# Rescheduling of the background fp32-to-bf16 weight conversion over two token blocks, with its waits and weight sources

A Trainium2 kernel in raw Bass for eight cores, reviewed for correctness before it was run.

## The reference

~~~python
import numpy as np
import jax
import jax.numpy as jnp
def _softmax(x, axis=-1):
    return jax.nn.softmax(x, axis=axis)
def _gelu(x):
    return jax.nn.gelu(x, approximate=True)
def _silu(x):
    return jax.nn.silu(x)
def _sigmoid(x):
    return jax.nn.sigmoid(x)
def _layernorm(x, axis=-1, eps=1e-5):
    m = jnp.mean(x, axis=axis, keepdims=True)
    v = jnp.var(x, axis=axis, keepdims=True)
    return (x - m) / jnp.sqrt(v + eps)
def _scatter_add(tgt, idx, src, axis=0):
    return tgt.at[idx].add(src)
def _segment_sum(src, seg, n):
    return jax.ops.segment_sum(src, seg, n)
kernel_name = 'mk_sandwich_d1_jaxref_4096_1839da'
def setup_inputs(seed: int = 0):
    np.random.seed(seed)
    _w = jnp.asarray
    def _L0_attn_setup():
        import math
        import jax, jax.numpy as jnp
        import numpy as np
        NUM_HEADS = 32
        HIDDEN = 4096
        HEAD_DIM = HIDDEN // NUM_HEADS
        NEG_INF = -1e+30
        def _alibi_slopes(n: int) -> jnp.ndarray:
            cp2 = 2 ** math.floor(math.log2(n))
            base = 2.0 ** (-2.0 ** (-(math.log2(cp2) - 3)))
            slopes = base ** np.arange(1, cp2 + 1, dtype=np.float64)
            if cp2 != n:
                extra_base = 2.0 ** (-2.0 ** (-(math.log2(2 * cp2) - 3)))
                rem = min(cp2, n - cp2)
                extra = extra_base ** np.arange(1, 1 + 2 * rem, 2, dtype=np.float64)
                slopes = np.concatenate([slopes, extra])
            return jnp.asarray(slopes, dtype=jnp.float32)
        key = jax.random.key(seed)
        k1, k2, k3 = jax.random.split(key, 3)
        B, S = (2, 2048)
        hidden_states = jax.random.normal(k1, (B, S, HIDDEN), dtype=jnp.float32)
        Wqkv = jax.random.normal(k2, (HIDDEN, NUM_HEADS * HEAD_DIM + 2 * HEAD_DIM), dtype=jnp.float32) * 0.02
        Wo = jax.random.normal(k3, (HIDDEN, HIDDEN), dtype=jnp.float32) * 0.02
        return {'hidden_states': hidden_states, 'Wqkv': Wqkv, 'Wo': Wo}
    _L0_attn_in = _L0_attn_setup()
    def _L0_ffn_setup():
        import jax, jax.numpy as jnp
        import numpy as np
        import math
        D = 4096
        TOKENS = (4, 2048)
        P = 0.8
        def conn_dense(kernel, x):
            w = jnp.where(kernel, jnp.asarray(1.0, x.dtype), jnp.asarray(-1.0, x.dtype))
            return x @ w
        def ei_dense(x, kernel, scale, p):
            in_dim = x.shape[-1]
            ne = round(in_dim * p)
            x_exc = x[..., :ne]
            x_inh = x[..., ne:]
            xx = jnp.concatenate([x_exc, -p / (1.0 - p) * x_inh], axis=-1)
            return scale * conn_dense(kernel, xx)
        key = jax.random.key(seed)
        ks = jax.random.split(key, 4)
        x = jax.random.normal(ks[0], (*TOKENS, D), dtype=jnp.float32)
        k0 = jax.random.bernoulli(ks[1], 0.5, (D, D))
        k1 = jax.random.bernoulli(ks[2], 0.5, (D, D))
        k2 = jax.random.bernoulli(ks[3], 0.5, (D, D))
        s = jnp.asarray(1.0 / math.sqrt(D), dtype=jnp.float32)
        return {'x': x, 'k0': k0, 's0': s, 'k1': k1, 's1': s, 'k2': k2, 's2': s}
    _L0_ffn_in = _L0_ffn_setup()
    _d = {
        "L0_attn_hidden_states": _L0_attn_in["hidden_states"],
        "L0_attn_Wqkv": _L0_attn_in["Wqkv"],
        "L0_attn_Wo": _L0_attn_in["Wo"],
        "L0_ffn_k0": _L0_ffn_in["k0"],
        "L0_ffn_s0": _L0_ffn_in["s0"],
        "L0_ffn_k1": _L0_ffn_in["k1"],
        "L0_ffn_s1": _L0_ffn_in["s1"],
        "L0_ffn_k2": _L0_ffn_in["k2"],
        "L0_ffn_s2": _L0_ffn_in["s2"],
    }
    _x0 = _d["L0_attn_hidden_states"]
    _d["L0_attn_hidden_states"] = jax.random.normal(jax.random.fold_in(jax.random.key(seed), 1), (8, 2048, 4096), dtype=_x0.dtype)
    del _x0
    return _d
def reference(L0_attn_hidden_states, L0_attn_Wqkv, L0_attn_Wo, L0_ffn_k0, L0_ffn_s0, L0_ffn_k1, L0_ffn_s1, L0_ffn_k2, L0_ffn_s2):
    def _L0_attn_ref(hidden_states, Wqkv, Wo):
        import math
        import jax, jax.numpy as jnp
        import numpy as np
        NUM_HEADS = 32
        HIDDEN = 4096
        HEAD_DIM = HIDDEN // NUM_HEADS
        NEG_INF = -1e+30
        def _alibi_slopes(n: int) -> jnp.ndarray:
            cp2 = 2 ** math.floor(math.log2(n))
            base = 2.0 ** (-2.0 ** (-(math.log2(cp2) - 3)))
            slopes = base ** np.arange(1, cp2 + 1, dtype=np.float64)
            if cp2 != n:
                extra_base = 2.0 ** (-2.0 ** (-(math.log2(2 * cp2) - 3)))
                rem = min(cp2, n - cp2)
                extra = extra_base ** np.arange(1, 1 + 2 * rem, 2, dtype=np.float64)
                slopes = np.concatenate([slopes, extra])
            return jnp.asarray(slopes, dtype=jnp.float32)
        B, S, H = hidden_states.shape
        nH, d = (NUM_HEADS, HEAD_DIM)
        scale = d ** (-0.5)
        qkv = hidden_states @ Wqkv
        q = qkv[..., :nH * d].reshape(B, S, nH, d)
        k = qkv[..., nH * d:nH * d + d]
        v = qkv[..., nH * d + d:]
        scores = jnp.einsum('bqhd,bkd->bhqk', q, k) * scale
        pos_q = jnp.arange(S)[:, None]
        pos_k = jnp.arange(S)[None, :]
        slopes = _alibi_slopes(nH)
        alibi = slopes[:, None, None] * (pos_k - pos_q).astype(jnp.float32)
        causal = pos_k <= pos_q
        scores = jnp.where(causal[None, None], scores + alibi[None], NEG_INF)
        probs = jax.nn.softmax(scores, axis=-1)
        attn = jnp.einsum('bhqk,bkd->bqhd', probs, v).reshape(B, S, H)
        return attn @ Wo
    def _L0_ffn_ref(x, k0, s0, k1, s1, k2, s2):
        import jax, jax.numpy as jnp
        import numpy as np
        import math
        D = 4096
        TOKENS = (4, 2048)
        P = 0.8
        def conn_dense(kernel, x):
            w = jnp.where(kernel, jnp.asarray(1.0, x.dtype), jnp.asarray(-1.0, x.dtype))
            return x @ w
        def ei_dense(x, kernel, scale, p):
            in_dim = x.shape[-1]
            ne = round(in_dim * p)
            x_exc = x[..., :ne]
            x_inh = x[..., ne:]
            xx = jnp.concatenate([x_exc, -p / (1.0 - p) * x_inh], axis=-1)
            return scale * conn_dense(kernel, xx)
        h = s0 * conn_dense(k0, x)
        h = jax.nn.relu(h) * 2.0
        h = ei_dense(h, k1, s1, P)
        h = jax.nn.relu(h) * 2.0
        return ei_dense(h, k2, s2, P)
    x = L0_attn_hidden_states
    x = x + _layernorm(_L0_attn_ref(_layernorm(x, axis=-1), L0_attn_Wqkv, L0_attn_Wo), axis=-1)
    x = x + _layernorm(_L0_ffn_ref(_layernorm(x, axis=-1), L0_ffn_k0, L0_ffn_s0, L0_ffn_k1, L0_ffn_s1, L0_ffn_k2, L0_ffn_s2), axis=-1)
    return x
~~~

## The kernel before

This version passed the check below.

Parts that the change does not touch are left out, as marked.

~~~python
import functools
import math
import contextlib
import numpy as np
import ml_dtypes
import concourse.bass as bass
import concourse.mybir as mybir
from concourse.bass_utils import run_bass_kernel_spmd
F32 = mybir.dt.float32
BF16 = mybir.dt.bfloat16
U8 = mybir.dt.uint8
AF = mybir.ActivationFunctionType
ALU = mybir.AluOpType
D = 4096
S = 2048
NH = 32
HD = 128
NE = 3277
TB = 512
NB = 4
EPS = 1e-5
SCALE = float(np.float32(HD ** -0.5))
NEG = -1e30
EI = -4.0
NS = 4
S0, S1 = 2, 3
PV0 = 4
VW = 132
# ... lines 29 to 32 left out
SLOPES = _slopes()
# ... lines 34 to 41 left out
def _subtiles(h, qq, kt):
    qs = max(0, kt * 128 - qq * 512)
    T = _tier(h)
# ... lines 45 to 65 left out
EB_COLS, EB_TAB = _plan_ebias()
ORDER = [("qkv", 0), ("wo", 0),
         ("qkv", 1), ("f1", 0), ("f2", 0), ("f3", 0), ("wo", 1),
         ("qkv", 2), ("f1", 1), ("f2", 1), ("f3", 1), ("wo", 2),
         ("qkv", 3), ("f1", 2), ("f2", 2), ("wo", 3), ("f3", 2),
         ("f1", 3), ("f2", 3), ("f3a", 3), ("f3b", 3)]
LN_AT = {("wo", 0): [(0, 1)], ("qkv", 1): [(1, 0)], ("wo", 1): [(0, 2)],
         ("qkv", 2): [(1, 1)], ("wo", 2): [(0, 3)], ("qkv", 3): [(1, 2)],
         ("f3", 2): [(1, 3)]}
LN2_AT = {("wo", 1): 0, ("wo", 2): 1, ("f1", 3): 2}
ATT_AT = {("f1", 0): 1, ("f1", 1): 2, ("f1", 2): 3}
QKV_ORDER = [32, 33] + list(range(32))
NTILES = {"qkv": 34, "wo": 32, "f1": 32, "f2": 32, "f3": 32, "f3a": 32, "f3b": 32}
LAYER = {"f1": 0, "f2": 1, "f3": 2, "f3a": 2, "f3b": 2}
ROWS = {"f3a": (0, 1), "f3b": (2, 3)}
def rows_of(stage):
    return ROWS.get(stage[0], (0, 1, 2, 3))
BASE, AFFB, EVAB, EVDB = {}, {}, {}, {}
_n = _a = _ea = _ed = 0
for _st in ORDER:
    BASE[_st], AFFB[_st], EVAB[_st], EVDB[_st] = _n, _a, _ea, _ed
    _n += NTILES[_st[0]]
    _a += 32 if _st[0] in LAYER else 0
    if _st[0] == "qkv":
        _ea += 34
    elif _st[0] not in ("f1", "f2"):
        _ea += 8 * len(rows_of(_st))
    _ed += 32 if _st[0] in ("f1", "f2") else 0
NT_ALL = _n
LNI = {(0, 0): 0}
for _st in ORDER:
    for _l in LN_AT.get(_st, []):
        LNI[_l] = len(LNI)
XUSE = []
for _st in ORDER:
    for _k, _i in LN_AT.get(_st, []):
        XUSE += [(_k, _i, tl) for tl in range(4)]
    if _st in LN2_AT:
        XUSE += [(2, LN2_AT[_st], tl) for tl in range(4)]
XI = {use: n for n, use in enumerate(XUSE)}
N1 = {use: n for n, use in enumerate([x for x in XUSE if x[0] == 1])}
N2 = {use: n for n, use in enumerate([x for x in XUSE if x[0] == 2])}
RQ = {}
for _tl in range(4):
    RQ["x", 0, 0, _tl] = len(RQ)
for _st in ORDER:
    if _st[0] == "qkv" and _st[1] > 0:
        RQ["y", _st[1] - 1] = len(RQ)
    if _st == ("f3", 2):
        RQ["y", 3] = len(RQ)
    if _st in LN2_AT:
        RQ["f", LN2_AT[_st]] = len(RQ)
    for _k, _i in LN_AT.get(_st, []):
        for _tl in range(4):
            RQ["x", _k, _i, _tl] = len(RQ)
RQ["f", 3, 0] = len(RQ)
RQ["f", 3, 1] = len(RQ)
def att_steps(i):
    return [(h, kt) for h in range(NH) for kt in range(4 * i + 4)]
def step_weight(i, h, kt):
    qs, wd, subs = _subtiles(h, i, kt)
    return max(wd + 140 * len(subs), 652)
@functools.lru_cache(None)
def att_due(i):
    steps, turn, move = {}, {}, {}
    n = len(att_steps(i))
    cost = [step_weight(i, h, kt) for h, kt in att_steps(i)] + [652, 652]
    for j in range(n + 2):
        if i == 0:
            at = 16 * (4 + j // 4) + 4 * (j % 4) + 1
        else:
            at = 1002 * sum(cost[:j]) // sum(cost)
        steps.setdefault((at // 16, at % 16), []).append(j)
        h = head_end(i, j - 2)
        if h is not None:
            m = at + 4
            while m % 16 not in (6, 7, 8, 9):
                m += 1
            turn.setdefault((m // 16, m % 16), []).append(h)
            move.setdefault((m // 16, m % 16 + 2), []).append(h)
    return steps, turn, move
def head_end(i, j):
    steps = att_steps(i)
    if 0 <= j < len(steps) and steps[j][1] == 4 * i + 3:
        return steps[j][0]
    return None
LATE0 = {123: (29, 0), 127: (30, 1), 130: (31, T0)}
NO_ATT = ({}, {}, {})
ATT_BASE = {}
_j = 0
for _i in range(4):
    ATT_BASE[_i] = _j
    _j += len(att_steps(_i))
def diag_count(i):
    return sum(NH * 4 for _ in range(i))
def t_slots(stage):
    if stage in LN2_AT:
        return [5 + 4 * tl for tl in range(4)], [3 + 4 * tl for tl in range(4)]
    if stage[0] == "qkv" and stage[1] > 1:
        return [9 + 6 * tl for tl in range(4)], [7 + 6 * tl for tl in range(4)]
    return [6 + 6 * tl for tl in range(4)], [4 + 6 * tl for tl in range(4)]
def build_program():
    nc = bass.Bass("TRN2", target_bir_lowering=False)
    x_h = nc.dram_tensor("x", [S, D], F32, kind="ExternalInput").ap()
    wq_h = nc.dram_tensor("wq", [34, 128, D], F32, kind="ExternalInput").ap()
    wo_h = nc.dram_tensor("wo", [32, 128, D], F32, kind="ExternalInput").ap()
    k_h = [nc.dram_tensor(f"k{n}", [32, 128, D], U8, kind="ExternalInput").ap()
           for n in range(3)]
    sv_h = nc.dram_tensor("svals", [1, 4], F32, kind="ExternalInput").ap()
    id_h = nc.dram_tensor("ident", [128, 128], BF16, kind="ExternalInput").ap()
    onr_h = nc.dram_tensor("onesrow", [1, 128], F32, kind="ExternalInput").ap()
    tri_h = nc.dram_tensor("tri", [128, 128], F32, kind="ExternalInput").ap()
    cs_h = nc.dram_tensor("cs", [128, 1], F32, kind="ExternalInput").ap()
    eb_h = nc.dram_tensor("ebias", [128, EB_TAB.shape[1]], F32,
                          kind="ExternalInput").ap()
    x1_h = nc.dram_tensor("x1sp", [S, D], F32, kind="Internal").ap()
    wqb_h = nc.dram_tensor("wqb", [34, 128, D], BF16, kind="Internal").ap()
    wob_h = nc.dram_tensor("wob", [32, 128, D], BF16, kind="Internal").ap()
    out_h = nc.dram_tensor("out", [S, D], F32, kind="ExternalOutput").ap()
    ctx = contextlib.ExitStack()
    def sbt(name, shape, dt):
        return ctx.enter_context(nc.sbuf_tensor(name, shape, dt))
    Xb = sbt("Xb", [128, 32 * TB], BF16)
    Qb = sbt("Qb", [128, 32 * TB], BF16)
    Ub = sbt("Ub", [128, 32 * TB], BF16)
    Vx = sbt("Vx", [128, 32 * TB], BF16)
    KT = sbt("KT", [128, S], BF16)
    Vb = sbt("Vb", [128, 16, VW], BF16)
    wst = sbt("wst", [128, NS, D], BF16)
    xf = sbt("xf", [128, D], F32)
    zn = sbt("zn", [128, D], BF16)
    PT = sbt("PT", [128, 4, TB], BF16)
    At = sbt("At", [128, 2, 4, 128], BF16)
    rc = sbt("rc", [128, 4], F32)
    eb = sbt("eb_sb", [128, EB_TAB.shape[1]], F32)
    idt = sbt("idt", [128, 128], BF16)
    onr = sbt("onr", [1, 128], F32)
    tri = sbt("tri_sb", [128, 128], F32)
    cs = sbt("cs_sb", [128, 1], F32)
    sv1 = sbt("sv1", [1, 4], F32)
    svec = sbt("svec", [128, 12], F32)
    cst = sbt("cst", [128, 2], F32)
    bnx = sbt("bnx", [128, 2, 8, 6], F32)
    mvx = sbt("mvx", [128, 2, 2], F32)
    lnx = sbt("lnx", [128, 2, 4], F32)
    rsx = sbt("rsx", [128, 2], F32)
    bny = sbt("bny", [128, 4, 8, 6], F32)
    mvy = sbt("mvy", [128, 4, 2], F32)
    rsy = sbt("rsy", [128, 4], F32)
    c1 = sbt("c1", [128, 4, 4], F32)
    bnf = sbt("bnf", [128, 4, 8, 6], F32)
    mvf = sbt("mvf", [128, 4, 2], F32)
    rsf = sbt("rsf", [128, 4], F32)
    cc = sbt("cc", [128, 4], F32)
    cm = sbt("cm", [128, 4], F32)
    pb = [ctx.enter_context(nc.psum_tensor(f"pb{n}", [128, 512], F32))
          for n in range(8)]
    pt = {n: pb[n].ap().bitcast(BF16).rearrange("p (c n) -> p c n", n=128)
          for n in (0, 1, T0, T0 + 1)}
    def sem(name):
        return ctx.enter_context(nc.semaphore(name))
    sCon = sem("sCon")
    sIni = sem("sIni")
    sSv = sem("sSv")
    sX0 = [sem(f"sX0_{n}") for n in range(4)]
    sX3 = [sem(f"sX3_{n}") for n in range(4)]
    sR3 = sem("sR3")
    sO3 = sem("sO3")
    sOUT3 = sem("sOUT3")
    sW = [sem(f"sW{n}") for n in range(NS)]
    sCvt = sem("sCvt")
    sAff = sem("sAff")
    sTile = sem("sTile")
    sEvA = sem("sEvA")
    sEvD = sem("sEvD")
    sST = sem("sST")
    sMSK = sem("sMSK")
    sEXP = sem("sEXP")
    sPV = sem("sPV")
    sNM = sem("sNM")
    sAT = sem("sAT")
    sATe = sem("sATe")
    sMv = sem("sMv")
    sRs = sem("sRs")
    sZN = sem("sZN")
    sTr = sem("sTr")
    sTev = sem("sTev")
    sXL = [sem("sXL0"), sem("sXL1")]
    sX1 = sem("sX1")
    sX1S = [sem("sX1S0"), sem("sX1S1")]
    sO2 = sem("sO2")
    sOUT = [sem("sOUT0"), sem("sOUT1")]
    def fm(buf, c):
        return buf[:, c * TB:(c + 1) * TB]
    def tm(buf, tl, lo, hi):
        return buf[:, tl * D + lo:tl * D + hi]
    def t_dst(buf, r, tl):
        return buf[:, :].rearrange("p (c n) -> p c n", n=TB)[
            :, r * 8:r * 8 + 8, tl * 128:(tl + 1) * 128]
    def rows32(lo, hi, tl):
        half = (lo, hi)[tl // 2].ap().bitcast(F32)
        return half[:, (tl % 2) * D:(tl % 2 + 1) * D]
    LN_DST = {0: Vx, 1: Xb}
    def ln_dst(kind, i):
        return Qb if (kind, i) == (1, 3) else LN_DST[kind]
    class Once:
        def __init__(self, e):
            self.e = e
            self.seen = {}
        def wait_ge(self, s, v):
            if v > self.seen.get(id(s), 0):
                self.seen[id(s)] = v
                self.e.wait_ge(s, v)
    with ctx:
        with nc.Block() as blk:
            @blk.gpsimd
            def _(gp):
                ncvt = nf = 0
                for stage in ORDER:
                    kind, i = stage
                    if stage == ("wo", 1):
                        gp.wait_ge(sCvt, 16 * 66)
                    for p in range(NTILES[kind]):
                        n = BASE[stage] + p
                        if kind == "qkv":
                            src = (wq_h if i < 2 else wqb_h)[QKV_ORDER[p]]
                        elif kind == "wo":
                            src = (wo_h if i < 1 else wob_h)[p]
                        else:
                            src = k_h[LAYER[kind]][p]
                        if n in (0, 2):
                            gp.wait_ge(sX0[n + 1], 32)
                        if n >= NS:
                            gp.wait_ge(sTile, n - NS + 1)
                        gp.dma_start(out=wst[:, n % NS, :], in_=src
                                     ).then_inc(sW[n % NS], 16)
                        if kind in LAYER and i == 0:
                            nf += 1
                            if ncvt < nf * 66 // 96:
                                if ncvt < 32:
                                    gp.dma_start(out=wob_h[ncvt], in_=wo_h[ncvt]
                                                 ).then_inc(sCvt, 16)
                                else:
                                    gp.dma_start(out=wqb_h[ncvt - 32],
                                                 in_=wq_h[ncvt - 32]
                                                 ).then_inc(sCvt, 16)
                                ncvt += 1
                gp.wait_ge(sOUT[0], 16 * len(N2))
                gp.wait_ge(sOUT[1], 16 * len(N2))
                gp.wait_ge(sOUT3, 16 * 8)
            @blk.sync
            def _(sy):
                for tl in range(4):
                    for hf in range(2):
                        sy.dma_start(out=rows32(Ub, Xb, tl)[:, hf * 2048:(hf + 1) * 2048],
                                     in_=x_h[tl * 128:(tl + 1) * 128,
                                             hf * 2048:(hf + 1) * 2048]
                                     ).then_inc(sX0[tl], 16)
                    if tl == 0:
                        for dst, src in ((idt[:], id_h), (onr[:], onr_h), (sv1[:], sv_h),
                                         (tri[:], tri_h), (cs[:], cs_h), (eb[:], eb_h)):
                            sy.dma_start(out=dst, in_=src).then_inc(sCon, 16)
                sy.wait_ge(sTile, 8)
                for u, use in enumerate(XUSE):
                    kind, i, tl = use
                    row = i * TB + tl * 128
                    src = x1_h if kind == 2 else x_h
                    for hf in range(2):
                        if u > 0:
                            pk, pi, ptl = XUSE[u - 1]
                            if pk < 2:
                                sy.wait_ge(sZN, 4 * LNI[pk, pi] + ptl + 1)
                            if pk == 1:
                                sy.wait_ge(sX1S[hf], 16 * (N1[XUSE[u - 1]] + 1))
                            if pk == 2:
                                sy.wait_ge(sOUT[hf], 16 * (N2[XUSE[u - 1]] + 1))
                        sy.dma_start(out=xf[:, hf * 2048:(hf + 1) * 2048],
                                     in_=src[row:row + 128,
                                             hf * 2048:(hf + 1) * 2048]
                                     ).then_inc(sXL[hf], 16)
                    for hf in range(2):
                        if kind == 1:
                            sy.wait_ge(sX1, 2 * N1[use] + hf + 1)
                            sy.dma_start(out=x1_h[row:row + 128,
                                                  hf * 2048:(hf + 1) * 2048],
                                         in_=xf[:, hf * 2048:(hf + 1) * 2048]
                                         ).then_inc(sX1S[hf], 16)
                        if kind == 2:
                            sy.wait_ge(sO2, 2 * N2[use] + hf + 1)
                            sy.dma_start(out=out_h[row:row + 128,
                                                   hf * 2048:(hf + 1) * 2048],
                                         in_=xf[:, hf * 2048:(hf + 1) * 2048]
                                         ).then_inc(sOUT[hf], 16)
                for tl in range(4):
                    sy.wait_ge(sTile, BASE[("f1", "f2")[tl // 2], 3] + 32)
                    for hf in range(2):
                        if tl == 0:
                            sy.wait_ge(sX1S[hf], 16 * len(N1))
                        row = 3 * TB + tl * 128
                        sy.dma_start(out=rows32(Qb, Ub, tl)[:, hf * 2048:(hf + 1) * 2048],
                                     in_=x1_h[row:row + 128, hf * 2048:(hf + 1) * 2048]
                                     ).then_inc(sX3[tl], 16)
                for tl in range(4):
                    for hf in range(2):
                        row = 3 * TB + tl * 128
                        sy.wait_ge(sO3, 2 * tl + hf + 1)
                        sy.dma_start(out=out_h[row:row + 128, hf * 2048:(hf + 1) * 2048],
                                     in_=rows32(Qb, Ub, tl)[:, hf * 2048:(hf + 1) * 2048]
                                     ).then_inc(sOUT3, 16)
            @blk.tensor
            def _(t):
                tw = Once(t)
                free = {}
                def bank(b):
                    if b in free:
                        tw.wait_ge(*free[b])
                    return pb[b]
                def weight(stage, p):
                    n = BASE[stage] + p
                    if stage[0] in LAYER:
                        tw.wait_ge(sAff, AFFB[stage] + p + 1)
                    else:
                        tw.wait_ge(sW[n % NS], 16 * (n // NS + 1))
                    return wst[:, n % NS, :]
                def pv(i, j):
                    h, kt = att_steps(i)[j]
                    qs, wd, _ = _subtiles(h, i, kt)
                    g = ATT_BASE[i] + j
                    hh = i * NH + h
                    tw.wait_ge(sEXP, g + 1)
                    for q in range(qs // 128, 4):
                        if kt == 0:
                            bank(PV0 + q)
                        m = t.matmul(pb[PV0 + q][:, 0:129],
                                     PT[:, g % 4, q * 128 - qs:q * 128 - qs + 128],
                                     Vb[:, kt, 0:129],
                                     start=(kt == 0), stop=(kt == 4 * i + q))
                        if kt == 4 * i + q:
                            free[PV0 + q] = (sNM, 4 * hh + q + 1)
                    m.then_inc(sPV, 1)
                def att_transpose(i, h, b):
                    hh = i * NH + h
                    tw.wait_ge(sNM, 4 * hh + 4)
                    bank(b)
                    for q in range(4):
                        m = t.transpose(pt[b][:, q, :], At[:, hh % 2, q, :], idt[:])
                    m.then_inc(sAT, 1)
                    free[b] = (sATe, hh + 1)
                def att(i, j):
                    if j >= 2:
                        pv(i, j - 2)
                    steps = att_steps(i)
                    if j >= len(steps):
                        return
                    h, kt = steps[j]
                    qs, wd, _ = _subtiles(h, i, kt)
                    g = ATT_BASE[i] + j
                    tw.wait_ge(sEvA, EVAB["qkv", i] + 2 + h + 1)
                    bank(S0 + g % 2)
                    t.matmul(pb[S0 + g % 2][:, 0:wd],
                             KT[:, kt * 128:(kt + 1) * 128],
                             Qb[:, h * TB + qs:(h + 1) * TB],
                             start=True, stop=True).then_inc(sST, 1)
                    free[S0 + g % 2] = (sEXP, g + 1)
                def transposes(kind, i, tl, r):
                    L = 4 * LNI[kind, i] + tl
                    rows = tm(Qb, tl, 0, D) if L < 4 else zn[:, :]
                    tw.wait_ge(sZN, L + 1)
                    b = T0 + r % 2
                    bank(b)
                    for c in range(8):
                        m = t.transpose(pt[b][:, c, :],
                                        rows[:, (r * 8 + c) * 128:
                                             (r * 8 + c + 1) * 128], idt[:])
                    m.then_inc(sTr, 1)
                    free[b] = (sTev, 4 * L + r + 1)
                def beside(stage, p, r):
                    for kind, i in LN_AT.get(stage, []):
                        for tl, slot in enumerate(t_slots(stage)[0]):
                            if slot == p:
                                transposes(kind, i, tl, r)
                def first_kv(tl):
                    tw.wait_ge(sTev, 4 * tl + 4)
                    for p in range(2):
                        w = weight(("qkv", 0), p)
                        for c in range(32):
                            xs = Vx[:, c * TB + tl * 128:c * TB + tl * 128 + 128]
                            wc = w[:, c * 128:(c + 1) * 128]
                            m = t.matmul(pb[p][:, tl * 128:(tl + 1) * 128],
                                         wc if p == 0 else xs, xs if p == 0 else wc,
                                         start=(c == 0), stop=(c == 31))
                        if tl == 3:
                            m.then_inc(sTile, 1)
                            free[p] = (sEvA, p + 1)
                def feature_major(stage, src, due, ai, off, fo):
                    kind, i = stage
                    for p in range(2 if stage == ("qkv", 0) else 0, NTILES[kind]):
                        w = weight(stage, p)
                        b = (BASE[stage] + p) % 2
                        bank(b)
                        if fo == 33 and p == 1:
                            for tl in range(4):
                                for c in range(32):
                                    m = t.matmul(
                                        pb[b][:, tl * 128:(tl + 1) * 128],
                                        src[:, c * TB + tl * 128:
                                            c * TB + tl * 128 + 128],
                                        w[:, c * 128:(c + 1) * 128],
                                        start=(c == 0), stop=(c == 31))
                                beside(stage, p, tl)
                            m.then_inc(sTile, 1)
                        else:
                            for c in range(32):
                                if kind == "f2" and p == 0 and c >= 29:
                                    tw.wait_ge(sEvD, EVDB["f1", i] + c + 1)
                                m = t.matmul(pb[b][:, :],
                                             w[:, c * 128:(c + 1) * 128],
                                             fm(src, c),
                                             start=(c == 0), stop=(c == 31))
                                if c == 31:
                                    m.then_inc(sTile, 1)
                                if c % 8 == 7:
                                    beside(stage, p, c // 8)
                                if c % 2 == 1:
                                    for j in due[0].get((off + p, c // 2), []):
                                        att(ai, j)
                                    for h in due[1].get((off + p, c // 2), []):
                                        att_transpose(ai, h, 1 - b)
                        if kind == "qkv":
                            free[b] = (sEvA, EVAB[stage] + p + 1)
                        else:
                            free[b] = (sEvD, EVDB[stage] + p + 1)
                def token_major(stage, src):
                    kind, i = stage
                    rows = rows_of(stage)
                    for s in range(8):
                        for g in range(4):
                            p = 4 * s + g
                            w = weight(stage, p)
# ... lines 505 to 509 left out
                            for ri, tl in enumerate(rows):
# ... lines 511 to 513 left out
                                for ii in range(8):
                                    c = g * 8 + ii
                                    m = t.matmul(
                                        pb[b][:, :],
                                        src[:, c * TB + tl * 128:
                                            c * TB + tl * 128 + 128],
                                        w[:, ii * 512:(ii + 1) * 512],
# ... lines 521 to 525 left out
                                beside(stage, p, tl)
                            if stage == ("wo", 0) and p == 0:
                                att_transpose(0, *LATE0[130])
                t.wait_ge(sCon, 6 * 16)
# ... lines 530 to 539 left out
                for stage in ORDER:
                    kind, i = stage
                    if kind == "qkv":
                        tw.wait_ge(sTev, 16 * (LNI[0, i] + 1))
                        feature_major(stage, Vx, att_due(0) if i == 0 else NO_ATT, 0, 0, 33)
# ... lines 545 to 561 left out
            def _(v):
# ... lines 563 to 567 left out
                def affine_to(kidx):
                    while done["aff"] < kidx:
                        a = done["aff"]
                        st = [x for x in ORDER if x[0] in LAYER
                              and AFFB[x] <= a < AFFB[x] + 32][0]
                        n = BASE[st] + a - AFFB[st]
                        vw.wait_ge(sW[n % NS], 16 * (n // NS + 1))
# ... lines 575 to 578 left out
                def row_stats(use):
                    kind, i, tl = use
                    L = 4 * LNI[kind, i] + tl
# ... lines 582 to 588 left out
                def normalise(use):
                    kind, i, tl = use
                    L = 4 * LNI[kind, i] + tl
# ... lines 592 to 661 left out
                def att_mask(i, j):
# ... lines 663 to 671 left out
                    if j >= 2:
                        h, kt = steps[j - 2]
                        q = kt - 4 * i
                        hh = i * NH + h
                        if q == 0 and hh >= 2:
                            vw.wait_ge(sAT, hh - 1)
                        if q >= 0:
# ... lines 679 to 689 left out
                def hidden(stage, dst, p):
# ... lines 691 to 705 left out
                    m.then_inc(sEvD, 1)
                def slice_stats(stage, s, src, st):
                    rows = rows_of(stage)
                    for ri, tl in enumerate(rows):
                        vw.wait_ge(sEvA, EVAB[stage] + len(rows) * s + ri + 1)
                        v.bn_stats(st[:, tl, s, :], tm(src, tl, s * 512, (s + 1) * 512))
                def whole_stats(st, mv, rows):
                    v.drain()
# ... lines 714 to 731 left out
                for stage in ORDER:
                    kind, i = stage
                    if kind == "qkv":
                        if i == 0:
                            due = att_due(0)
# ... lines 737 to 751 left out
                    elif kind in ("f1", "f2"):
# ... lines 753 to 760 left out
                        for p in range(32):
# ... lines 762 to 767 left out
                            hidden(stage, dst, p)
                            if p >= 2 and p % 3 == 0:
                                next(side, None)
                        for _ in side:
                            pass
                    else:
                        src, st, mv = (Ub, bny, mvy) if kind == "wo" else (Xb, bnf, mvf)
                        sides = [ln0(li) if k == 0 else ln1(li)
                                 for k, li in LN_AT.get(stage, [])]
# ... lines 777 to 783 left out
                        for s in range(8):
                            for g in range(4):
                                if kind != "wo":
                                    affine_to(AFFB[stage] + min(4 * s + g + 3, ahead))
                                if g == 1 and s > 0:
                                    slice_stats(stage, s - 1, src, st)
                                p = 4 * s + g
                                if kind == "f3" and not (
                                        p < 24 and p % 6 in (2, 3, 5)):
                                    continue
                                if kind == "f3b" and p % 4:
                                    continue
                                for side in sides:
# ... lines 797 to 800 left out
                        else:
                            for side in sides:
                                for _ in side:
                                    pass
                        slice_stats(stage, 7, src, st)
                        whole_stats(st, mv, rows_of(stage))
                for _ in last_residual((2, 3)):
                    pass
            @blk.scalar
            def _(s):
# ... lines 811 to 819 left out
                def rstd_row(kind, i, tl):
                    L = 4 * LNI[kind, i] + tl
                    rstd(("x", kind, i, tl), mvx[:, L % 2, 1:2],
                         rsx[:, L % 2:L % 2 + 1])
                def t_evac(kind, i, tl):
                    L = 4 * LNI[kind, i] + tl
# ... lines 826 to 863 left out
                for stage in ORDER:
                    kind, i = stage
                    if kind == "qkv":
                        due = att_due(0) if i == 0 else NO_ATT
                        for p in range(34):
# ... lines 869 to 884 left out
                            m.then_inc(sEvA, 1)
                            if i > 0 and p == (3 if i > 1 else 0):
                                rstd(("y", i - 1), mvy[:, :, 1], rsy[:, :])
                        if i == 0:
# ... lines 889 to 902 left out
                    else:
                        dst = Ub if kind == "wo" else Xb
                        rows = rows_of(stage)
                        for sl in range(8):
                            for g in range(4):
                                p = 4 * sl + g
                                beside(stage, p)
                                if g == 3:
                                    sw.wait_ge(sTile, BASE[stage] + p + 1)
                                    for ri, tl in enumerate(rows):
# ... lines 913 to 922 left out
                                        m.then_inc(sEvA, 1)
                                if p == 0 and stage in LN2_AT:
                                    rstd(("f", LN2_AT[stage]), mvf[:, :, 1], rsf[:, :])
                                if p == 0 and kind == "f3b":
                                    rstd(("f", 3, 0), mvf[:, 0:2, 1], rsf[:, 0:2])
                                if kind == "f3b" and p in (8, 12, 16, 20):
                                    add_constant((p - 8) // 4)
                                if p == 0 and stage == ("f3", 2):
                                    rstd(("y", 3), mvy[:, :, 1], rsy[:, :])
                rstd(("f", 3, 1), mvf[:, 2:4, 1], rsf[:, 2:4])
# ... lines 933 to 944 left out
def _by_features(w):
    nf = w.shape[1] // 128
    return np.ascontiguousarray(
        w.reshape(32, 128, nf, 128).transpose(2, 1, 0, 3)).reshape(nf, 128, D)
def _by_slices(w):
    return np.ascontiguousarray(
# ... lines 951 to 973 left out
~~~

## The change

The kernel copies the attention weights once into bf16 DRAM buffers (`wob_h`, `wqb_h`) so that later token blocks load half the bytes. The change spreads those 66 conversion DMAs over the FFN stages of blocks 0 and 1, where all of them used to fall in block 0, easing DMA pressure there. The wait before `("wo", 1)` is reduced to the 32 output-projection tiles it needs, and the wait for all 66 moves to `("qkv", 3)`. `("qkv", 2)` therefore loads from the fp32 `wq_h`, because its bf16 copy is not complete yet.

~~~diff
--- before.py
+++ after.py
@@ -283,13 +283,15 @@
                 ncvt = nf = 0
                 for stage in ORDER:
                     kind, i = stage
                     if stage == ("wo", 1):
+                        gp.wait_ge(sCvt, 16 * 32)
+                    if stage == ("qkv", 3):
                         gp.wait_ge(sCvt, 16 * 66)
                     for p in range(NTILES[kind]):
                         n = BASE[stage] + p
                         if kind == "qkv":
-                            src = (wq_h if i < 2 else wqb_h)[QKV_ORDER[p]]
+                            src = (wq_h if i < 3 else wqb_h)[QKV_ORDER[p]]
                         elif kind == "wo":
                             src = (wo_h if i < 1 else wob_h)[p]
                         else:
                             src = k_h[LAYER[kind]][p]
@@ -298,11 +300,11 @@
                         if n >= NS:
                             gp.wait_ge(sTile, n - NS + 1)
                         gp.dma_start(out=wst[:, n % NS, :], in_=src
                                      ).then_inc(sW[n % NS], 16)
-                        if kind in LAYER and i == 0:
+                        if kind in LAYER and i < 2:
                             nf += 1
-                            if ncvt < nf * 66 // 96:
+                            if ncvt < nf * 66 // 190:
                                 if ncvt < 32:
                                     gp.dma_start(out=wob_h[ncvt], in_=wo_h[ncvt]
                                                  ).then_inc(sCvt, 16)
                                 else:
~~~

## The check

The check is the build for the chip, then a run in the instruction-level simulator with its race detector on. The run must end, and the outputs must be finite and agree with the reference within bounds. The ways it can end:

A. it passes
B. a data race: two accesses to the same memory (SBUF, PSUM or DRAM) that nothing orders, a PSUM bank conflict among them
C. a semaphore race: a wait that different increments can meet, or an increment or clear that is not ordered with a wait and can change what the wait sees
D. deadlock or hang: instructions wait on each other for ever, whether the build finds the cycle, the simulator stops, or the run times out
E. NaN or inf turns up in an output or on the way
F. wrong values: finite, but they differ from the reference by more than the check allows
G. a read of memory that was never written or still holds another tile's data, or an access out of bounds
H. the build refuses the kernel: no space, an operand or instruction that the hardware rules do not allow, or a check of the builder such as low-precision accumulation
I. the chip stops the program with an error

## The review, before the run

The change touches only the gpsimd queue: the DRAM buffers `wob_h` and `wqb_h`, the semaphore `sCvt`, and the source of the `qkv` 2 loads.

**Order of stages.** `f1`, `f2` and `f3` of block 0 all come before `("wo", 1)`, which makes 96 FFN tiles. The same stages of block 1 come before `("wo", 2)` and `("qkv", 3)`, which makes 192. Both new waits have enough DMAs issued ahead of them, so neither can hang.

**Total count.** `ncvt < nf * 66 // 190` reaches 66 at nf = 190. The rate is below one per tile, so one DMA per tile keeps up. All 66 are issued before `("qkv", 3)`. `gp.wait_ge(sCvt, 16 * 66)` asks for 1056, the whole total, so only the completion of every conversion can meet it. Reads of `wqb_h` in `qkv` 3 and of `wob_h` in `wo` 3 are safe.

**Count at `("wo", 1)`.** This is the place that deserves the least trust.
- Conversion index 31, which writes `wob_h[31]`, is issued when `nf*66//190` first reaches 32. At nf = 93 that is 6138//190 = 32.
- At nf = 95, 95·66 = 6270 = 33·190, so the bound is 33 and a thirty-third DMA goes out. It writes `wqb_h[0]` and also does `.then_inc(sCvt, 16)`.
- At nf = 96 the bound is still 33.

So 33 DMAs, worth 528 increments, are issued before `gp.wait_ge(sCvt, 16 * 32)`, which asks for 512. The wait can pass while 16 increments are missing, and nothing says which.

No wait on `sCvt` lies between conversions 31 and 32. The `sTile` waits order weight-slot reuse by the tensor engine, not these DRAM-to-DRAM copies. Issue from one queue does not order completion either: the Trainium skill's "DMA: Bandwidth & Descriptors" says completion is not FIFO per issuing engine, and that two DMAs in flight on one semaphore can satisfy a wait early.

Increments from the copy into `wqb_h[0]` can therefore stand in for those of the copy into `wob_h[31]`. The `sCvt` wait then gives the load of `wob_h[31]` in `wo` 1 no firm ordering after its writer. In simulated time the older copies have very likely landed, since two FFN weight tiles separate the last two issues. A wrong value is therefore unlikely, but a race detector judges ordering.

The old version had one wait for all 66, which was unambiguous. The rest of the kernel follows the same discipline: `sX0[tl]` and `sX3[tl]` are split by tile, `sXL`, `sX1S` and `sOUT` by half, and `sCon` and `sOUT3` are waited for at their totals. The new partial wait is the only one that breaks it. A separate semaphore for the `wob` copies, or holding the thirty-third DMA until after the wait, would close it.

**Weight sources.** `wq_h if i < 3` gives `qkv` 2 the fp32 tiles, cast to bf16 by the gpsimd DMA exactly as for blocks 0 and 1. Shape, layout and rounding are unchanged. The conversions only read `wq_h`, so sharing that source is harmless.

**Slots.** `sW[n % NS]` still gets one 16 per tile, and reuse is still guarded by `sTile >= n - NS + 1`. Safe.

**Uninitialised reads.** Tiles 0–31 are issued before `wo` 1 and all of `wqb_h` before `qkv` 3. The only gap is the weak wait above.

**PSUM, SBUF, numerics and build.** No instruction, operand form or allocation changes. Safe.

Chances: A 14%, B 11%, C 70%, D 1%, E 0.5%, F 1%, G 1.5%, H 0.5%, I 0.5%.

Forecast: C.

## The result

The version failed with a semaphore race.

~~~text
SemaphoreRace: Pool (I-469) waits for semaphore $118 sCvt >= 512, which can be met by Pool (I-461) (incremented it to 512) and also by Pool (I-466) (incremented it to 528): on hardware the wait may pass after either.
~~~

## The repair

A later version passed the same check. Against the failing version:

~~~diff
--- before.py
+++ after.py
@@ -228,18 +228,19 @@
     sIni = sem("sIni")
     sSv = sem("sSv")
     sX0 = [sem(f"sX0_{n}") for n in range(4)]
     sX3 = [sem(f"sX3_{n}") for n in range(4)]
     sR3 = sem("sR3")
     sO3 = sem("sO3")
     sOUT3 = sem("sOUT3")
     sW = [sem(f"sW{n}") for n in range(NS)]
     sCvt = sem("sCvt")
+    sCvq = sem("sCvq")
     sAff = sem("sAff")
     sTile = sem("sTile")
     sEvA = sem("sEvA")
     sEvD = sem("sEvD")
     sST = sem("sST")
     sMSK = sem("sMSK")
     sEXP = sem("sEXP")
     sPV = sem("sPV")
     sNM = sem("sNM")
@@ -280,19 +281,19 @@
         with nc.Block() as blk:
             @blk.gpsimd
             def _(gp):
                 ncvt = nf = 0
                 for stage in ORDER:
                     kind, i = stage
                     if stage == ("wo", 1):
                         gp.wait_ge(sCvt, 16 * 32)
                     if stage == ("qkv", 3):
-                        gp.wait_ge(sCvt, 16 * 66)
+                        gp.wait_ge(sCvq, 16 * 34)
                     for p in range(NTILES[kind]):
                         n = BASE[stage] + p
                         if kind == "qkv":
                             src = (wq_h if i < 3 else wqb_h)[QKV_ORDER[p]]
                         elif kind == "wo":
                             src = (wo_h if i < 1 else wob_h)[p]
                         else:
                             src = k_h[LAYER[kind]][p]
                         if n in (0, 2):
@@ -304,19 +305,19 @@
                         if kind in LAYER and i < 2:
                             nf += 1
                             if ncvt < nf * 66 // 190:
                                 if ncvt < 32:
                                     gp.dma_start(out=wob_h[ncvt], in_=wo_h[ncvt]
                                                  ).then_inc(sCvt, 16)
                                 else:
                                     gp.dma_start(out=wqb_h[ncvt - 32],
                                                  in_=wq_h[ncvt - 32]
-                                                 ).then_inc(sCvt, 16)
+                                                 ).then_inc(sCvq, 16)
                                 ncvt += 1
                 gp.wait_ge(sOUT[0], 16 * len(N2))
                 gp.wait_ge(sOUT[1], 16 * len(N2))
                 gp.wait_ge(sOUT3, 16 * 8)
             @blk.sync
             def _(sy):
                 for tl in range(4):
                     for hf in range(2):
                         sy.dma_start(out=rows32(Ub, Xb, tl)[:, hf * 2048:(hf + 1) * 2048],
~~~

## Which parts matter

Each of these was run through the same check:

- only the part of the repair at lines 237 to 237 (from `sAff = sem("sAff")`) of the failing version: failed with a semaphore race, as before
- the repair without its part at lines 289 to 289 (from `gp.wait_ge(sCvt, 16 * 66)`) of the failing version: deadlocked ("DeadlockException: Deadlock detected! / simulate(): machine quiescent with 5 timeline(s) still parked — deadlock: /   core 0 I-1686: parked on SemWait { wait: SyncWait { sync_type: semaphore, id: 138, ant_name: Some("sX1"), wait_mode: sem_ge_imm, wait_value: Some(17), wait_reg: None }, receive_overhead_ns: 0 }")
- the repair without its part at lines 313 to 313 (from `).then_inc(sCvt, 16)`) of the failing version: failed with a semaphore race, as before

## Why

**The fault.** Two families of conversion copies share one semaphore. Both branches, `gp.dma_start(out=wob_h[ncvt], ...)` and `gp.dma_start(out=wqb_h[ncvt - 32], ...)`, end in `.then_inc(sCvt, 16)`. The new wait `gp.wait_ge(sCvt, 16 * 32)` asks for a part of that shared count. It is meant to say that the 32 `wob_h` copies have landed, but it can only say that 512 increments have arrived.

**The arithmetic.** Conversion c is issued at the first `nf` where `nf * 66 // 190` reaches c + 1.
- Conversion 31, the copy into `wob_h[31]`, comes at nf = 93 (6138 // 190 = 32).
- Conversion 32, the copy into `wqb_h[0]`, comes at nf = 95 (6270 // 190 = 33).
- nf = 96 is the last FFN tile of block 0, and the bound is still 33. The stage `("wo", 1)` follows.

So 33 copies, worth 528, stand in the queue ahead of a wait for 512.

The instruction numbers agree with this count. Each weight tile in this stretch emits a `sTile` wait and a load:
- conversion 31 is I-461;
- the tiles of nf = 94 and nf = 95 take I-462 to I-465;
- conversion 32 is I-466;
- the tile of nf = 96 takes I-467 and I-468;
- the `sCvt` wait is I-469.

The tool names exactly these: I-461 brings `sCvt` to 512, I-466 to 528, and I-469 may pass after either. The waits in between are on `sTile`, which the tensor engine increments. None of them orders one conversion after the other.

The earlier version waited for `16 * 66` when all 66 copies had been issued, so its threshold was the full total.

**The repair.** It adds `sCvq` and moves the `wqb_h` increments to it. `sCvt` then ends at 32 · 16 = 512, the wait before `("wo", 1)` asks for its total, and no later copy can stand in. At `("qkv", 3)` the wait becomes `16 * 34` = 544, which is the total of `sCvq`. This is a cure and does more than silence the check: each wait can now be met only when every copy it guards has landed.

**What the part runs decide.**
- The declaration of `sCvq` alone fails as before.
- Without the moved increment, the same kind of race returns, so that line removes the fault.
- Without the changed wait, the run deadlocks. `sCvt` stops at 512, so the Pool wait for 1056 at the head of `("qkv", 3)` can never be met, and the loads after it are never issued. The parked instruction printed waits for `sX1` >= 17. By `2 * N1[use] + hf + 1` that is N1 = 8, the first row tile of (1, 2), which `LN_AT` places in `("qkv", 3)`. It is therefore a consequence further down. The changed wait does not remove the race; it is needed because the total of `sCvt` fell.

The `i < 3` weight source has no part in the race, and the repair leaves it alone. The pace of `66 // 190` matters to the race because it puts a thirty-third copy before the wait. Another pace, or holding that copy until after the wait, was not run.

**Not settled.** The failing run reports the semaphore race and nothing further. It does not show whether any `wob_h` load would have read stale data.

## On a chip

The wait could pass early on a chip: the Trainium skill's "DMA: Bandwidth & Descriptors" says each of the 16 DMA engines posts its own increment and that two DMAs in flight on one semaphore can satisfy a wait before the earlier one has landed, so the wait alone does not show that every `wob_h` copy has landed. Whether a `wob_h` load would then read unfinished bytes is doubtful here. The same page says that an increment lands only after every earlier write from its DMA engine. The first `wob_h` load also waits for `sTile` >= 193, which needs a tile loaded after conversions 0 to 30, and the load of `wob_h[31]`, the last of `("wo", 1)`, waits for `sTile` >= 224, which needs tiles loaded after conversion 31. That cover comes from the order of the weight loads and not from the `sCvt` wait. No chip run is shown.

## The review in hindsight

The forecast was right. The deciding step was to count the copies ahead of the new wait and not only compare its threshold with the number of copies it guards: "So 33 DMAs, worth 528 increments, are issued before `gp.wait_ge(sCvt, 16 * 32)`, which asks for 512." The tool gives the same two values, 512 and 528.

The review also checked that nothing between the two copies waits on `sCvt`, which separates this place from partial waits that are gated. It kept the letter C apart from F by noting that a wrong value was unlikely in simulated time; it gave no separate argument against B. The first cure it proposed, a separate semaphore for the `wob` copies, separates the two counts as the repair does, which gives the new semaphore to the `wqb` copies; the wait left on `sCvt` would then need the total of the `wqb` copies. Its second, holding the thirty-third DMA, was not run. No flaw in the argument shows up in the runs.

## What to carry to other kernels

When a change lowers a wait from a semaphore's full total to a part of it, count every increment that can be issued before that wait passes, not only those it is meant to cover. One DMA too many on the same semaphore makes the wait ambiguous unless something else, such as another wait, holds that DMA back until the others have landed, since DMAs from one queue are not guaranteed to complete in order. Give each group that is waited for separately its own semaphore, and when increments move, change every wait on the old one whose threshold counted them too: here the repair with the old threshold kept deadlocked.
